# A change to a kernel

A Trainium2 kernel in raw Bass. Each change is traced through the code before it is run; then its result is given, and at the end why.

## The inputs

From the reference program:

~~~python
kernel_name = 'mk_perceiver_d2_seqx_r8_9fe096'
~~~

The reference program's inputs, by name, type and shape:

~~~text
x: float32 [32, 64, 512]
ctx_4096: float32 [32, 128, 512]
L0_xattn_Wq: float32 [1536, 512]
L0_xattn_Wk: float32 [384, 512]
L0_xattn_Wv: float32 [384, 512]
L0_xattn_Wo: float32 [512, 1536]
L0_attn_Wq: float32 [512, 512]
L0_attn_bq: float32 [512]
L0_attn_Wk: float32 [512, 512]
L0_attn_bk: float32 [512]
L0_attn_Wv: float32 [512, 512]
L0_attn_bv: float32 [512]
L0_attn_Wo: float32 [512, 512]
L0_attn_bo: float32 [512]
L0_ffn_gate_w: float32 [512, 8]
L0_ffn_up_w: float32 [512, 1024]
L0_ffn_down_w: float32 [1024, 512]
L0_ffn_fc1_w: float32 [512, 256]
L0_ffn_fc2_w: float32 [256, 512]
L0_ffn_expert_w: float32 [256, 256]
L0_ffn_ln_gamma: float32 [512]
L0_ffn_ln_beta: float32 [512]
L1_xattn_Wq: float32 [512, 4096]
L1_xattn_Wk: float32 [512, 512]
L1_xattn_Wv: float32 [512, 512]
L1_xattn_Wo: float32 [4096, 512]
L1_attn_Wq: float32 [512, 512]
L1_attn_Wk: float32 [512, 128]
L1_attn_Wv: float32 [512, 128]
L1_attn_Wo: float32 [512, 512]
L1_ffn_W: float32 [512, 512]
L1_ffn_b: float32 [512]
~~~

## The kernel

This version passes the check below. Parts that the changes do not touch are left out, as marked.

~~~python
from contextlib import ExitStack
import numpy as np
import concourse.bass as bass
from concourse import mybir
F32 = mybir.dt.float32
BF16 = mybir.dt.bfloat16
ALU = mybir.AluOpType
ACT = mybir.ActivationFunctionType
AX = mybir.AxisListType
P = 128
B, L, D = 32, 64, 512
S = 128
KC = D // P
NT = B * L // P
GB = 4
GT = GB * L // P
NG = B // GB
# ... lines 18 to 20 left out
HI, LO = 0, 1
PASSES = ((HI, HI), (HI, LO), (LO, HI))
PREP_T = 4
XT = 2
# ... lines 25 to 31 left out
        self.fills = [("q", n) for n in range(self.nh // 2)] + [("kc", 0), ("kl", 0), ("vc", 0), ("vl", 0)]
# ... lines 33 to 53 left out
            self.splits = {(6, 0): [0], (6, 1): [1], (6, 2): [2]}
SBIAS = ("bq", "bk", "bv", "bo")
class Self:
    def __init__(self, name, rope):
        self.name, self.rope = name, rope
# ... lines 59 to 65 stand in the diff
        self.nf = len(self.fills)
        self.nqk = self.nf - 2
        self.nrope = 3 if rope else 0
        self.pairs = 8 if rope else 16
class Ffn:
    name = "L0_ffn"
    hidden, lat, experts = 1024, 256, 8
    fills = [("u", 0), ("u", 1), ("u", 2), ("f", 0), ("u", 3), ("e", 0), ("g", 0)]
    nf = len(fills)
    chunks = [("up", 0, 2), ("up", 2, 2), ("fc1", 0, KC), ("gate", 0, KC), ("expert", 0, 2),
              ("fc2", 0, 2), ("down", 0, 4), ("down", 4, 4)]
    need = {"u": 2, "f": 3, "g": 4, "e": 5, "down": 8}
A0 = Self("L0_attn", False)
A1 = Self("L1_attn", True)
# ... lines 80 to 90 left out
STAGES = (X0, A0, F0, X1, A1)
def build(nc, a, out, layers=6):
    ctx = ExitStack()
    with ctx:
        def sb(name, shape, dt):
            return ctx.enter_context(nc.sbuf_tensor(name, shape, dt))
        def sem(name):
            return ctx.enter_context(nc.semaphore(name))
        banks = ctx.enter_context(nc.psum_tensor("bank", [P, 8, 512], F32))
# ... lines 100 to 105 stand in the diff
        neghalf = sb("neghalf", [P, NT], F32)
        credit = sb("credit", [P, 8], F32)
        carrier = sb("carrier", [P, 8], F32)
        scales = sb("scales", [P, 4], F32)
        stats = sb("stats", [P, NT, 6], F32)
        meanvar = sb("meanvar", [P, NT, 2], F32)
        vareps = sb("vareps", [P, NT], F32)
        rstd = sb("rstd", [P, NT], F32)
# ... lines 114 to 116 left out
        xg = sb("xg", [P, 2, GT, 2, KC, P], BF16)
# ... lines 118 to 151 left out
        for c, early, low, mid, late in ((X0, 0, None, None, None), (X1, 12392, 28776, 55872, 59968)):
# ... lines 153 to 193 left out
        w.pT, w.satt = cv([2, 2, KC, 2, P], BF16), cv([GT, 2, KC, P], BF16, 34816)
# ... lines 195 to 206 left out
        w.pT, w.satt = cv([2, 2, KC, 2, P], BF16), cv([GT, 2, KC, P], BF16, 49728)
# ... lines 208 to 238 left out
        sm = {n: sem(n) for n in names}
# ... lines 240 to 320 left out
        def score_view(c, n):
            at = 2 + 2 * (n % 2)
# ... lines 323 to 340 left out
        def cross_slot(c, g, u, last):
            order = []
            def put(what, n, ahead=0):
                if what in ("scores", "exp", "norm", "top"):
                    ahead, n = divmod(n, GB)
                if not (last and g + ahead >= NG):
                    order.append((what, n, g + ahead))
# ... lines 348 to 377 left out
        def swdst(c, part, name, i, n):
            if name in SBIAS:
                t, at = (btop, brows)[part], SBIAS.index(name)
# ... lines 381 to 385 left out
        def self_slot(c, U, u):
            order = []
            if c.rope:
                fills = {0: [(4, 1), (5, 1)], 1: [(6, 1), (7, 1)], 2: [(0, 2), (1, 2)], 3: [(2, 2), (3, 2)]}
            else:
                fills = {0: [(2, 1), (3, 1)], 1: [(4, 1)], 2: [(5, 1), (0, 2)], 3: [(1, 2)]}
            def put(what, n, ahead=0):
                if what not in ("fill", "xg", "low"):
                    ahead, n = divmod(n, UNITS)
                if U + ahead < NG:
                    order.append((c, what, n, U + ahead, (U + ahead) % 2, 0, 0))
# ... lines 397 to 408 stand in the diff
                put("fill", n, ahead)
            put("sum", u + 3)
            if c.rope and u != 1:
                put("low", {2: 0, 3: 1, 0: 2}[u], 1 if u == 0 else 2)
            return order
        ROWS = (("r1", 0), ("r2", 1), ("ra", 2), ("rp", 2), ("r3", 3), ("r4", 4))
        def rows(what, t, s):
            return (None, what, t, s, 0, 0, 0)
        def each(c, what, U=0, ns=range(KC)):
            return [(c, what, n, U, U % 2, 0, U % NG) for n in ns]
# ... lines 419 to 431 left out
        def cross_rest(c):
            ahead = [n for u in (2, 3) for n, _ in c.early[u] + c.late[u]]
            def put(*what):
                return [(c, w, n, U, U % 2, 0, U) for w, n, U in what]
# ... lines 436 to 439 left out
        def self_rest(c, left):
            def put(*what):
                return [(c, w, n, U, U % 2, 0, 0) for w, n, U in what]
            def fill(n, U):
                return [("fill", n, U)] + ([("low", n // 2, U)] if c.fills[n][0] == "r" else [])
            f = [fill(n, U) for n, U in left]
            half = (len(f) + 1) // 2
            return [put(("scores", 0, 0), *f[0], ("sum", 0, 0), *sum(f[1:half], [])),
                    put(("scores", 1, 0), ("top", 0, 0), *f[half], ("sum", 1, 0), *sum(f[half + 1:], [])),
                    put(("scores", 2, 0), ("top", 1, 0), ("sum", 2, 0))]
# ... lines 450 to 457 stand in the diff
            return [(where + 4 * g + (1 if n == 0 else 3), g * GT + n, s) for g in range(NG) for n in range(GT)]
        def lay_rows(slots, finals):
            for at, t, s in finals:
                for k, later in ROWS if s < 5 else ROWS[0:1]:
                    while len(slots) < at + later + 1:
                        slots.append([])
                    slots[at + later].append(rows(k, t, s))
        def weights_in(slots, c, first, at):
            slots[first] += each(c, "load", 0, [0, 1])
            for n, where in enumerate(at):
                slots[where] += each(c, "w", 0, [n])
                if n + 2 < len(c.chunks):
                    slots[where + 1] += each(c, "load", 0, [n + 2])
        def lead(slots, end, c, ahead):
            for where, *what in ahead:
                slots[end + where] += [(c, w, n, U, U % 2, 0, 0) for w, n, U in what]
        def ffn_slot(fills, t):
            U, n = t // GT, t % GT
            fills = fills + [None] * 4
            slot = [rows(k, t - 3, 3) for k in ("ra", "rp") if 3 <= t < NT + 3 and layers > 3] + fills[0:1] + (each(F0, "yn", (t - 1) // GT, [(t - 1) % GT]) if 0 < t <= NT else [])
            slot += fills[1:2] + ([rows("r2", t - 2, 3)] if 1 < t < NT + 2 and layers > 3 else []) + fills[2:3]
            slot += each(F0, "xadd", (t - 1) // GT, [(t - 1) % GT]) if 0 < t <= NT else []
            slot += fills[3:4] + ([rows("r1", t - 1, 3)] if 0 < t <= NT and layers > 3 else [])
            slot += each(F0, "xg", U + 2, [0]) if n == 0 and U + 2 < NG else []
            slot += each(F0, "down", U, [n]) if t < NT else []
            return [e for e in slot if e]
        def middle():
            slots = []
            finals = cross_last(slots, X0)
            if layers > 1:
                end = len(slots) - 1
                weights_in(slots, A0, 2, [4, 8, 12, 16, 19, 20, 21, 22])
                lead(slots, end, A0, [(-8, ("xg", 0, 0)), (-6, ("zero", 0, 0), ("fill", 0, 0)), (-5, ("fill", 1, 0)), (-4, ("xg", 0, 1)),
                                      (-3, ("fill", 2, 0)), (-1, ("fill", 3, 0))])
                slots += self_rest(A0, [(4, 0), (5, 0), (0, 1), (1, 1)])
# ... lines 493 to 510 stand in the diff
                slots += cross_rest(X1)
                for t in (NT, NT + 1, NT + 2):
                    slots[at + t] = ffn_slot([], t) + slots[at + t]
                slots += cross_head(X1, 0, False)
                weights_in(slots, X1, at + 1, [at + 4, at + 6, at + 8, at + 9])
                slots[at + 8] += each(X1, "cin", 0)
                slots[at + 10] += each(X1, "ctx", 0, [0, 1])
                slots[at + 11] += each(X1, "ctx", 0, [2, 3]) + each(X1, "xin", 0, [0]) + each(X1, "cin", 1)
                slots[at + 13] += each(X1, "ctx", 1, [0, 1]) + each(X1, "xin", 1, [0])
                slots[at + 14] += each(X1, "ctx", 1, [2, 3])
                slots[at + 15] += each(X1, "cin", 2)
            lay_rows(slots, [r for r in finals if r[2] < layers])
            if layers > 3:
                for t in range(NT):
                    slots[at + t + 3].append(rows("r3", t, 3))
                    slots[at + t + 4].append(rows("r4", t, 3))
            return slots
        def closing():
            slots = []
# ... lines 530 to 543 stand in the diff
                for where, t, s in finals:
                    if s == 5 and t % PREP_T == PREP_T - 1:
                        while len(slots) < where + 2:
                            slots.append([])
                        slots[where + 1].append((F1, "scales", t // PREP_T, 0, 0, 0, 0))
# ... lines 549 to 564 left out
        def tail_order():
            order = []
# ... lines 567 to 592 left out
        def _(sp):
# ... lines 594 to 601 left out
            def chunk_in(c, n, h=0):
# ... lines 603 to 619 left out
                _, stage = chunk_dst(c, HI, n)
# ... lines 621 to 746 left out
        def _(pool):
# ... lines 748 to 826 left out
            def tail_step(what, n, *_):
                if what == "weights" and n == 1:
                    pool.wait_ge(sm["o_full"], T0[A1]["o_full"])
# ... lines 830 to 841 left out
        def _(act):
            def row_step(what, t, s, *_):
                T = s * NT + t
                if what == "ra":
# ... lines 846 to 848 left out
                    act.activation(xr[:, T % XT, HI], xn[:, T % XT], ACT.Copy).then_inc(sm["xr_hi"], 1)
            def cross(t0, c):
                def step(what, n, U, par, h, g):
                    late = not (isinstance(U, int) and U < 2)
                    if what == "w":
                        if n in c.out_w:
                            act.wait_ge(sm["o_full"], t0["o_full"] + h * NT)
                        w_split_hi(act, c, n, h)
                    elif what == "ctx":
                        if late and n == 0:
                            act.wait_ge(sm["proj_full"], t0["proj_full"] + (U - 2) * c.nf + (c.nf - 1))
                        act.wait_ge(ctx_in[par][n], 8 * t0["ctx"] + (U - par) * 8 + 16)
                        act.activation(xb[c].cT[:, par, HI, n, :], xb[c].cstage[:, par, n, :], ACT.Copy).then_inc(sm["ctx_hi"], 1)
                    elif what == "fill":
                        kind, m = c.fills[n]
                        act.wait_ge(sm["proj_full"], t0["proj_full"] + U * c.nf + (n + 1))
# ... lines 865 to 885 left out
                    elif what == "top":
# ... lines 887 to 889 left out
                        act.activation(xb[c].xpb[:, n % 2, :, 0:KEYS], xb[c].probs[:, n % 2], ACT.Copy).then_inc(sm["top_ok"], 1)
                    elif what == "pv":
                        act.wait_ge(sm["pv_full"], t0["pv_full"] + U * GB + (n + 1))
                        dst = xb[c].att[0:c.hd, n // 2, HI, :].rearrange("p (h t) -> p h t", h=c.nh)[:, :, 64 * (n % 2):64 * (n % 2) + 64]
                        act.activation(dst, pv_ps[0:c.hd, 0:c.nh * L].rearrange("p (h t) -> p h t", h=c.nh), ACT.Copy).then_inc(sm["pv_hi"], 1)
                return step
            def self_(t0, c):
                b = ab[c]
# ... lines 898 to 905 stand in the diff
                        ps = proj_ps[n % 2]
                        F = t0["proj_full"] + U * c.nf + (n + 1)
                        late = not (isinstance(U, int) and U < 2)
                        if kind == "r":
                            w = GT * P * (1 if m == 2 else 2)
                            act.wait_ge(sm["rope_ok"], t0["rope_ok"] + U * c.nrope + (m + 1))
                            rt = rt1[:, 0:w].rearrange("p (c t) -> p c t", t=GT * P)
                        else:
                            act.wait_ge(sm["proj_full"], F)
                            rt = ps[:, 0:2 * GT * P].rearrange("p (c t) -> p c t", t=GT * P)
                        if kind in "qk" and c.rope:
                            w = GT * P * (2 if kind == "q" else 1)
                            act.activation(raw32[:, 0:w], ps[:, 0:w], ACT.Copy).then_inc(sm["proj_hi"], 1)
# ... lines 919 to 927 left out
                        else:
                            if late:
                                act.wait_ge(sm["s_full"], t0["s_full"] + (U - 1) * UNITS)
                            if kind == "k" or m == 2:
                                to = sk[:, par, HI, 0:1, :] if c.rope else sk[:, par, HI, 2 * m:2 * m + 2, :]
                                act.activation(to, rt, ACT.Copy).then_inc(sm["proj_hi"], 1)
                            else:
                                for x in range(2):
                                    e = act.activation(query_io(c, par, HI, m, x), rt.rearrange("p c (b t) -> p c b t", b=GB), ACT.Copy, scale=emask[:, x:x + 1])
# ... lines 937 to 939 left out
                        act.activation(sc[:, n % 2], sc[:, n % 2], ACT.Exp, scale=HD ** -0.5).then_inc(sm["exp_ok"], 1)
                    elif what == "top":
                        act.wait_ge(sm["p_ok"], t0["p_ok"] + U * UNITS + (n + 1))
                        if not (isinstance(U, int) and U == 0 and n < 2):
                            act.wait_ge(pt_in[n % 2], 16 * (t0["pt"] // 2) + U * 32 + 16 * (n // 2))
# ... lines 945 to 951 stand in the diff
                    if what == "w":
                        if n == 0:
                            act.wait_ge(sm["o_full"], T0[A0]["o_full"])
                        if c.chunks[n][0] == "down":
                            act.wait_ge(sm["proj_full"], t0["proj_full"])
                        w_split_hi(act, c, n, 0)
                    elif what == "fill":
# ... lines 959 to 962 left out
                        act.wait_ge(sm["proj_full"], F)
                        if kind == "u":
# ... lines 965 to 968 left out
                            act.activation(hT[par][:, HI, 2 * m:2 * m + 2, :], sq32[:, m % 2].rearrange("p (c t) -> p c t", c=2),
                                           ACT.Copy).then_inc(sm["h_hi"], 1)
                        elif kind == "f":
                            act.activation(fT[:, HI], two, ACT.Copy).then_inc(sm["proj_hi"], 1)
                        elif kind == "e":
                            act.activation(eT[:, par, HI], two, ACT.Copy).then_inc(sm["proj_hi"], 1)
                        else:
                            act.activation(logits, ps[:, 0:8 * GT].rearrange("p (m e) -> p m e", m=GT), ACT.Copy).then_inc(sm["proj_hi"], 1)
                    elif what == "down":
                        N = U * GT + n
                        act.wait_ge(sm["o_full"], t0["o_full"] + N + 1)
                        act.wait_ge(sm["pv_free"], 1 + t0["pv_free"] + N)
                        act.activation(shared, out_ps[:, :], ACT.Copy).then_inc(sm["sh_ok"], 1)
                return step
            program(act, {Cross: cross, Self: self_, Ffn: ffn0, None: row_step, F1: lambda *_: None})
            if layers == 6:
                act.wait_ge(sm["rnd_ok"], 1)
                for what, T in tail_order():
# ... lines 987 to 1000 left out
                    elif what == "turn":
                        act.wait_ge(sm["q_turn"], T + 1)
                        act.activation(xqT[:, T % 2], bank[T % 2][:, 0:KC * P // 2].bitcast(BF16).rearrange("p (k t) -> p k t", k=KC),
                                       ACT.Copy).then_inc(sm["q_evac"], 1)
# ... lines 1005 to 1010 left out
        def _(dve):
            dve.memset(credit[:, 0:1], 0.0).then_inc(sm["proj_free"], 2)
            dve.memset(credit[:, 1:2], 0.0).then_inc(sm["w_free"], 2)
            dve.memset(credit[:, 4:5], 0.0).then_inc(sm["pv_free"], 1)
# ... lines 1015 to 1041 left out
            def cross(t0, c):
                def step(what, n, U, par, h, g):
# ... lines 1044 to 1066 left out
                    elif what == "pv":
                        dve.wait_ge(sm["pv_hi"], t0["pv_hi"] + U * GB + (n + 1))
                        at = [xb[c].att[0:c.hd, n // 2, part, :].rearrange("p (h t) -> p h t", h=c.nh)[:, :, 64 * (n % 2):64 * (n % 2) + 64]
# ... lines 1070 to 1076 left out
            def self_(t0, c):
                b = ab[c]
                sk, sc, satt = b.sk, b.sc, b.satt
                def step(what, n, U, par, h, g):
                    if what == "w":
                        w_split_lo(dve, c, n, 0)
                    elif what == "fill":
# ... lines 1084 to 1087 left out
                        if kind in "qk" and c.rope:
# ... lines 1089 to 1092 left out
                            dve.tensor_tensor(rt1[:, 0:g * L].rearrange("p (g t) -> p g t", g=g), ps[:, 0:g * L].rearrange("p (g t) -> p g t", g=g),
                                              cos.unsqueeze(1).to_broadcast([P, g, L]), ALU.mult).then_inc(sm["proj_free"], 1)
                        elif kind == "r":
                            g = GB * (1 if m == 2 else 2)
                            dve.wait_ge(sm["proj_full"], F)
                            dve.tensor_tensor(rt2[:, 0:g * L].rearrange("p (g t) -> p g t", g=g), ps[:, 0:g * L].rearrange("p (g t) -> p g t", g=g),
                                              sin.unsqueeze(1).to_broadcast([P, g, L]), ALU.mult).then_inc(sm["proj_free"], 1)
# ... lines 1100 to 1107 left out
                        elif kind == "k":
                            dve.wait_ge(sm["proj_hi"], F)
                            dve.tensor_tensor(sk[:, par, LO, 2 * m:2 * m + 2, :], two, sk[:, par, HI, 2 * m:2 * m + 2, :],
                                              ALU.subtract).then_inc(sm["proj_free"], 1)
# ... lines 1112 to 1117 left out
                    elif what == "low":
                        w = GT * P * (1 if n == 2 else 2)
                        dve.wait_ge(sm["proj_hi"], t0["proj_full"] + U * c.nf + (2 * n + 2))
# ... lines 1121 to 1129 left out
                    elif what == "scores":
                        dve.wait_ge(sm["s_full"], t0["s_full"] + U * UNITS + (n + 1))
                        groups = self_ps.rearrange("p r (c k) -> p r c k", k=L)
                        dve.tensor_reduce(smax[:, n % 2], groups, AX.X, ALU.max, negate=True).then_inc(sm["nmax"], 1)
# ... lines 1134 to 1136 left out
                        dve.tensor_tensor(sc[:, n % 2].rearrange("p (r c) k -> p r c k", r=KC), groups,
                                          smax[:, n % 2].rearrange("p (r c) -> p r c", r=KC).unsqueeze(3).to_broadcast([P, KC, KC, L]),
                                          ALU.add).then_inc(sm["shifted"], 1)
                    elif what == "sum":
                        dve.wait_ge(sm["exp_ok"], t0["exp_ok"] + U * UNITS + (n + 1))
                        dve.tensor_reduce(ssum[:, n % 2], sc[:, n % 2], AX.X, ALU.add).then_inc(sm["summed"], 1)
                        dve.wait_ge(sm["summed"], t0["summed"] + U * UNITS + (n + 1))
# ... lines 1144 to 1151 stand in the diff
                return step
            def ffn0(t0, c):
                def step(what, n, U, par, h, g):
                    if what == "w":
                        w_split_lo(dve, c, n, 0)
                    elif what == "fill":
                        kind, m = c.fills[n]
                        ps = proj_ps[(U * c.nf + n) % 2]
                        F = t0["proj_full"] + U * c.nf + (n + 1)
# ... lines 1161 to 1164 left out
                        elif kind == "f":
                            dve.tensor_tensor(fT[:, LO], two, fT[:, HI], ALU.subtract).then_inc(sm["proj_free"], 1)
                        elif kind == "e":
                            dve.tensor_tensor(eT[:, par, LO], two, eT[:, par, HI], ALU.subtract).then_inc(sm["proj_free"], 1)
# ... lines 1169 to 1174 left out
                    elif what == "down":
# ... lines 1176 to 1180 left out
                        dve.scalar_tensor_tensor(out=y32, in0=pv_ps[:, :], scalar=gsum[:, par, n:n + 1], in1=shared,
                                                 op0=ALU.mult, op1=ALU.add).then_inc(sm["pv_free"], 1)
                        dve.wait_ge(sm["pv_free"], 1 + t0["pv_free"] + N + 1)
# ... lines 1184 to 1193 left out
                    elif what == "yn":
# ... lines 1195 to 1197 left out
                        dve.tensor_scalar(yn, y32, ymv[:, 0:1], yrstd, ALU.subtract, ALU.mult).then_inc(sm["y_n"], 1)
# ... lines 1199 to 1264 left out
        def _(pe):
# ... lines 1266 to 1268 left out
            def product(ps, stat, mov, first, last):
                for n, (s, m) in enumerate(PASSES):
                    mm = pe.matmul(ps, stat(s), mov(m), start=first and n == 0, stop=last and n == 2,
                                   skip_group_check=True)
                return mm
            def cross(t0, c):
                hd = c.hd
                wq, wk, wv, wo, cT, att = xb[c].wq, xb[c].wk, xb[c].wv, xb[c].wo, xb[c].cT, xb[c].att
# ... lines 1277 to 1281 left out
                def step(what, n, U, par, h, g):
                    if what == "fill":
# ... lines 1284 to 1288 left out
                        if n == 0:
                            pe.wait_ge(xg_in[par], 8 * GT * t0["xg"] + (U - par) * (8 * GT) + 16 * GT)
                        if kind == "kc":
                            pe.wait_ge(sm["ctx_ok"], t0["ctx_ok"] + U * KC + KC)
                        if kind == "q":
                            for j in range(2):
                                hh = 2 * m + j
                                for k in range(KC):
                                    mm = product(ps[0:hd, j * GB * L:(j + 1) * GB * L],
                                                 lambda s: w(wq, s, k, hh * hd, (hh + 1) * hd),
                                                 lambda s: xg[:, par, :, s, k, :], k == 0, k == KC - 1)
                        elif kind == "kc":
                            for k in range(KC):
                                mm = product(ps[0:hd, :], lambda s: w(wk, s, k, 0, hd), lambda s: cT[:, par, s, k, :],
                                             k == 0, k == KC - 1)
                        elif kind == "kl":
                            for k in range(KC):
                                mm = product(ps[0:hd, 0:GB * L], lambda s: w(wk, s, k, 0, hd),
                                             lambda s: xg[:, par, :, s, k, :], k == 0, k == KC - 1)
                        elif kind == "vc":
                            for b in range(GB):
                                for k in range(KC):
                                    mm = product(ps[:, b * hd:(b + 1) * hd], lambda s: cT[:, par, s, k, b * S:(b + 1) * S],
                                                 lambda s: w(wv, s, k, 0, hd), k == 0, k == KC - 1)
                        else:
                            for t in range(GT):
                                for k in range(KC):
                                    mm = product(ps[:, t * hd:(t + 1) * hd], lambda s: xg[:, par, t, s, k, :],
                                                 lambda s: w(wv, s, k, 0, hd), k == 0, k == KC - 1)
                        mm.then_inc(sm["proj_full"], 1)
                    elif what == "scores":
                        if n == 0:
                            pe.wait_ge(sm["proj_free"], 2 + t0["proj_full"] + U * c.nf + c.nqk)
                        if not (isinstance(U, int) and U == 0 and n < 2):
                            pe.wait_ge(sm["exp_ok"], t0["exp_ok"] + U * GB + (n - 1))
                        for j in range(c.pairs):
                            mm = product(score_view(c, n)[:, j // 2, j % 2, :],
                                         lambda s: q_view(c, par, s)[:, n, 2 * j:2 * j + 2, :].rearrange("p h t -> p (h t)"),
                                         lambda s: xb[c].kT[0:hd, par, s, n, :], True, True)
                        mm.then_inc(sm["s_full"], 1)
                    elif what == "pv":
                        pe.wait_ge(pt_in[n % 2], 16 * (t0["pt"] // 2) + U * 32 + 16 * (n // 2 + 1))
                        if n == 0:
                            pe.wait_ge(sm["proj_free"], 2 + t0["proj_full"] + U * c.nf + c.nf)
                        pe.wait_ge(sm["pv_free"], t0["pv_free"] + U * GB + (n + 1))
# ... lines 1334 to 1337 left out
                        for i, (stat, chunk) in enumerate(terms):
                            mm = pe.matmul(pv_ps[0:hd, 0:m], stat, turned[:, :, chunk, :], start=i == 0, stop=i == 4,
                                           skip_group_check=True)
                        mm.then_inc(sm["pv_full"], 1)
                    elif what == "out":
                        pe.wait_ge(sm["pv_free"], U * GB + t0["pv_free"] + (2 * n + 3))
# ... lines 1344 to 1346 left out
                        if c is X1 and isinstance(U, int) and U == 0 and n == 0:
                            pe.wait_ge(sm["sh_ok"], T0[X1]["sh_ok"])
                        for q_ in range(c.nh):
                            mm = product(out_ps[:, :], lambda s: att[0:hd, n, s, q_ * P:(q_ + 1) * P],
                                         lambda s: wo[0:hd, s, q_ * D:(q_ + 1) * D], q_ == 0, q_ == c.nh - 1)
                        mm.then_inc(sm["o_full"], 1)
                return step
            def self_(t0, c):
# ... lines 1355 to 1361 stand in the diff
                def step(what, n, U, par, h, g):
                    if what == "fill":
                        kind, m = c.fills[n]
                        ps = proj_ps[n % 2]
                        pe.wait_ge(sm["proj_free"], t0["proj_free"] + U * c.nf + (n + 1))
                        if U == 0 and m == 0:
                            weights(kind)
                        if n == 0:
                            pe.wait_ge(xg_in[par], 8 * GT * t0["xg"] + (U - par) * (8 * GT) + 16 * GT)
                        if kind in "qk":
                            w = sw["wq" if kind == "q" else "wk"]
                            for j in range(1 if kind == "k" and c.rope else 2):
                                ch = 2 * m + j
                                for k in range(KC):
                                    mm = product(ps[:, j * GT * P:(j + 1) * GT * P], lambda s: w[:, s, k, ch * P:(ch + 1) * P],
                                                 lambda s: xg[:, par, :, s, k, :], k == 0, k == KC - 1 and c.rope)
                                if not c.rope:
                                    mm = pe.matmul(ps[:, j * GT * P:(j + 1) * GT * P], brows[:, "qk".index(kind), ch * P:(ch + 1) * P],
                                                   row0[:, :].unsqueeze(1).to_broadcast([P, GT, P]), start=False, stop=True,
                                                   skip_group_check=True)
                        elif kind == "r":
                            wd = GT * P * (1 if m == 2 else 2)
                            pe.wait_ge(sm["proj_hi"], t0["proj_hi"] + U * c.nf + n)
                            mm = pe.matmul(ps[:, 0:wd], perm, raw32[:, 0:wd], start=True, stop=True)
                        else:
                            for k in range(KC):
                                mm = product(ps[:, 0:kw], lambda s: xg[:, par, m, s, k, :], lambda s: sw["wv"][:, s, k, 0:kw],
                                             k == 0, k == KC - 1 and c.rope)
                            if not c.rope:
                                mm = pe.matmul(ps[:, :], row0[:, :], brows[:, 2, :], start=False, stop=True, skip_group_check=True)
                        mm.then_inc(sm["proj_full"], 1)
                    elif what == "scores":
# ... lines 1394 to 1403 left out
                        for ch in range(KC):
                            for i, (x, y) in enumerate(PASSES):
                                for r in range(KC):
                                    rows = slice(32 * r, 32 * r + 32)
                                    mm = pe.matmul(self_ps[:, r, ch * L:(ch + 1) * L],
                                                   sq[rows, par, x, ch, 2 * tile + b].rearrange("p e t -> p (e t)"),
                                                   sk[rows, par, y, 0 if c.rope else ch, tok:tok + L],
                                                   start=False, stop=i == 2, skip_group_check=True)
                        mm.then_inc(sm["s_full"], 1)
                    elif what == "pv":
                        tile, b = unit(n)
                        pe.wait_ge(pt_in[n % 2], 16 * (t0["pt"] // 2) + U * 32 + 16 * (n // 2 + 1))
# ... lines 1416 to 1428 stand in the diff
                    elif what == "out":
                        pe.wait_ge(sm["pv_free"], 1 + t0["pv_free"] + U * GT + (n + 1))
                        pe.wait_ge(sm["o_free"], t0["o_free"] + U * GT + (n + 1))
                        if U == 0 and n == 0:
                            weights("o")
                        if c is A1 and layers == 6 and U * GT + n == TERNARY + 1:
                            pe.wait_ge(sm["wm"], 1)
                        for k in range(KC):
                            mm = product(out_ps[:, :], lambda s: satt[:, n, s, k, :], lambda s: sw["wo"][:, s, k, :],
                                         k == 0, k == KC - 1 and c.rope)
                        if not c.rope:
                            mm = pe.matmul(out_ps[:, :], row0[:, :], brows[:, 3, :], start=False, stop=True, skip_group_check=True)
                        mm.then_inc(sm["o_full"], 1)
                return step
            def ffn0(t0, c):
                def step(what, n, U, par, h, g):
                    if what == "fill":
# ... lines 1446 to 1448 left out
                        if U == 0 and m == 0:
                            pe.wait_ge(sm["w_free"], 2 + t0["w_hi"] + c.need[kind])
                        if n == 0:
                            pe.wait_ge(xg_in[par], 8 * GT * t0["xg"] + (U - par) * (8 * GT) + 16 * GT)
                        if kind in "uf":
                            w = fw["up" if kind == "u" else "fc1"]
                            for j in range(2):
                                ch = 2 * m + j
                                for k in range(KC):
                                    mm = product(ps[:, j * GT * P:(j + 1) * GT * P], lambda s: w[:, s, k, ch * P:(ch + 1) * P],
                                                 lambda s: xg[:, par, :, s, k, :], k == 0, k == KC - 1)
                        elif kind == "e":
                            pe.wait_ge(sm["proj_free"], 2 + t0["proj_free"] + U * c.nf + c.fills.index(("f", 0)) + 1)
                            for j in range(2):
                                for k in range(2):
                                    mm = product(ps[:, j * GT * P:(j + 1) * GT * P],
                                                 lambda s: fw["expert"][:, s, k, j * P:(j + 1) * P],
                                                 lambda s: fT[:, s, k, :], k == 0, k == 1)
                        else:
                            for t in range(GT):
                                for k in range(KC):
                                    mm = product(ps[:, 8 * t:8 * t + 8], lambda s: xg[:, par, t, s, k, :], lambda s: fw["gate"][:, s, k, :],
                                                 k == 0, k == KC - 1)
                        mm.then_inc(sm["proj_full"], 1)
                    elif what == "down":
# ... lines 1474 to 1477 left out
                        if N == 0:
                            pe.wait_ge(sm["w_free"], 2 + t0["w_hi"] + c.need["down"])
                            pe.wait_ge(sm["o_free"], 1 + t0["o_free"])
                        for k in range(8):
                            mm = product(out_ps[:, :], lambda s: hT[par][:, s, k, n * P:(n + 1) * P],
                                         lambda s: fw["down"][:, s, k, :], k == 0, k == 7)
                        mm.then_inc(sm["o_full"], 1)
                        pe.wait_ge(sm["pv_free"], t0["pv_free"] + N + 1)
                        for k in range(2):
                            mm = product(pv_ps[:, :], lambda s: eT[:, par, s, k, n * P:(n + 1) * P],
                                         lambda s: fw["fc2"][:, s, k, :], k == 0, k == 1)
                        mm.then_inc(sm["pv_full"], 1)
                return step
            def tail_step(what, n, *_):
                if what == "weights" and n == 2:
                    pe.wait_ge(sm["wsum"], 1)
                    pe.wait_ge(sm["rnd_ok"], 1)
                    pe.wait_ge(sm["o_free"], 1 + T0[A1]["o_free"] + TERNARY + 1)
                    pe.matmul(out_ps[:, 0:1], ones, wabs, start=True, stop=True).then_inc(sm["wsum_ps"], 1)
            program(pe, {Cross: cross, Self: self_, Ffn: ffn0, None: lambda *_: None, F1: tail_step})
            if layers == 6:
# ... lines 1499 to 1502 left out
                for what, T in tail_order():
                    if what == "turn":
# ... lines 1505 to 1507 left out
                        for k in range(KC):
                            mm = pe.transpose(bank[T % 2][:, k * P // 2:(k + 1) * P // 2].bitcast(BF16), xq[:, T % 2, k * P:(k + 1) * P], identb[:, :])
                        mm.then_inc(sm["q_turn"], 1)
                    elif what == "y":
# ... lines 1512 to 1514 left out
                        for k in range(KC):
                            mm = pe.matmul((pv_ps, out_ps)[T % 2][:, :], xqT[:, T % 2, k, :], tw[:, k, :], start=k == 0, stop=k == KC - 1)
# ... lines 1517 to 1528 left out
    low, high = lo_f / l0, hi_f / l0
# ... lines 1530 to 1570 left out
~~~

## The check

Each version is built for the chip and then run in the instruction-level simulator with its race detector on. The run must end, and the outputs must be finite and agree with the reference within bounds. A version can fail by a data race, a semaphore race, a deadlock, NaN or inf, wrong values, a read of memory that it has not written, or a refusal by the build. The simulator fills memory that was never written with NaN and refuses most reads of bytes that still belong to an earlier tile.

## Change 1, to the kernel above

~~~diff
--- before.py
+++ after.py
@@ -59,7 +59,7 @@
         self.kvc = 1 if rope else KC
         if rope:
             self.fills = [("q", 0), ("r", 0), ("q", 1), ("r", 1), ("k", 0), ("r", 2), ("v", 0), ("v", 1)]
-            self.chunks = [("wq", 0, KC), ("wk", 0, KC), ("wv", 0, KC), ("wo", 0, KC)]
+            self.chunks = [("wo", 0, KC), ("wq", 0, KC), ("wk", 0, KC), ("wv", 0, KC)]
         else:
             self.fills = [("q", 0), ("q", 1), ("k", 0), ("k", 1), ("v", 0), ("v", 1)]
             self.chunks = [("wq", 0, KC), ("wk", 0, KC), ("wv", 0, KC), ("wo", 0, KC)] + [(n, 0, 1) for n in SBIAS]
@@ -100,6 +100,7 @@
         bank = [banks[:, i, :] for i in range(8)]
         proj_ps, score_ps, turn_ps, pv_ps, out_ps = bank[0:2], bank[2:4], bank[4:6], bank[6], bank[7]
         self_ps = banks[:, 2:6, 0:4 * L]
+        self_pv = [bank[6].rearrange("p (x m) -> p x m", x=2), banks[:, 2:4, 4 * L:8 * L]]
         scratch = [nc.dram_tensor(f"xn_scratch{i}", (NT, P, 2, KC, P), BF16).ap() for i in range(2)]
         X = sb("X", [P, NT, D], F32)
         identf = sb("identf", [P, P], F32)
@@ -397,12 +398,10 @@
             if u == 0:
                 put("xg", 0, 2)
             put("pv", u)
-            if u % 2:
-                put("pve", u // 2)
             put("fill", *fills[u][0])
-            t = U * GT + u // 2 - 1
-            if u % 2 == 0 and t >= 0:
-                order.append((c, "out", t % GT, t // GT, t // GT % 2, 0, 0))
+            t = U * GT + (u + 1) // 2 - (2 if u % 2 else 1)
+            if t >= 0:
+                order.append((c, "out" if u % 2 else "pve", t % GT, t // GT, t // GT % 2, 0, 0))
             put("top", u + 2)
             put("scores", u + 3)
             for n, ahead in fills[u][1:]:
@@ -450,8 +449,8 @@
         def self_stage(slots, c):
             where, s = len(slots), STAGES.index(c) + 1
             slots += [self_slot(c, U, u) for U in range(NG) for u in range(UNITS)]
-            slots.append([(c, "out", GT - 1, NG - 1, (NG - 1) % 2, 0, 0)])
-            return [(where + 2 * t + 2, t, s) for t in range(NT)]
+            slots += [[(c, what, GT - 1, NG - 1, (NG - 1) % 2, 0, 0)] for what in ("pve", "out")]
+            return [(where + 2 * t + 3, t, s) for t in range(NT)]
         def cross_last(slots, c):
             where, s = len(slots), STAGES.index(c) + 1
             slots += cross_head(c, KV - 1, True)
@@ -493,18 +492,19 @@
                 at = len(slots)
                 finals += self_stage(slots, A0)
             if layers > 2:
-                end = len(slots) - 2
+                end = len(slots) - 3
                 weights_in(slots, F0, at - 9, [at - 2, at - 1, at + 6, at + 10, at + 14, at + 18, end - 1, end])
                 lead(slots, end, F0, [(-7, ("xg", 0, 0)), (-5, ("fill", 0, 0)), (-4, ("fill", 1, 0)), (-3, ("xg", 0, 1), ("fill", 2, 0)),
                                       (-2, ("fill", 3, 0)), (-1, ("fill", 4, 0)), (0, ("fill", 5, 0), ("fill", 6, 0), ("norms", 0, 0))])
-                at = len(slots) - 1
-                last = slots.pop()
+                at = len(slots) - 2
+                (out,), (pve,) = slots.pop(), slots.pop()
                 for t in range(NT):
                     U, n = t // GT, t % GT
                     fills = each(F0, "fill", U + 1, (range(0, 4), range(4, 7))[n]) if U + 1 < NG else []
                     if U + 1 == NG and layers > 3:
                         fills = each(X1, "fill", 0, range(4 * n, 4 * n + 4))
-                    slots.append((last if t == 0 else []) + ffn_slot(fills, t))
+                    slot = ffn_slot(fills, t)
+                    slots.append([pve] + slot[0:2] + [out] + slot[2:] if t == 0 else slot)
                 if layers == 3:
                     slots.append(ffn_slot([], NT))
             if layers > 3:
@@ -530,14 +530,15 @@
             finals = cross_last(slots, X1)
             if layers > 4:
                 end = len(slots) - 1
-                weights_in(slots, A1, end - 17, [end - 6, end - 5, end - 5, end - 3])
-                lead(slots, end, A1, [(-8, ("xg", 0, 0)), (-6, ("zero", 0, 0)), (-4, ("xg", 0, 1), ("fill", 0, 0)), (-3, ("fill", 1, 0), ("low", 0, 0)),
-                                      (-2, ("fill", 2, 0), ("fill", 3, 0), ("low", 1, 0)), (-1, ("fill", 4, 0), ("fill", 5, 0), ("low", 2, 0))])
-                slots += self_rest(A1, [(6, 0), (7, 0), (0, 1), (1, 1), (2, 1), (3, 1)])
+                weights_in(slots, A1, end - 17, [end - 9, end - 8, end - 6, end - 5])
+                lead(slots, end, A1, [(-9, ("xg", 0, 0)), (-6, ("zero", 0, 0)), (-5, ("fill", 0, 0)), (-4, ("xg", 0, 1), ("fill", 1, 0), ("low", 0, 0)),
+                                      (-3, ("fill", 2, 0), ("fill", 3, 0), ("low", 1, 0)), (-2, ("fill", 4, 0), ("fill", 5, 0), ("low", 2, 0)),
+                                      (-1, ("fill", 6, 0)), (0, ("fill", 7, 0))])
+                slots += self_rest(A1, [(0, 1), (1, 1), (2, 1), (3, 1)])
                 at = len(slots)
                 finals += self_stage(slots, A1)
                 if layers > 5:
-                    for n, where in enumerate((4, 8, 11, 13)):
+                    for n, where in enumerate((4, 8, 12, 14)):
                         slots[at + where].append((F1, "weights", n, 0, 0, 0, 0))
             lay_rows(slots, [r for r in finals if r[2] < layers])
             if layers > 5:
@@ -898,8 +899,8 @@
                 sk, sc, pb, satt = b.sk, b.sc, b.pb, b.satt
                 def step(what, n, U, par, h, g):
                     if what == "w":
-                        if c is A1 and n == 0:
-                            act.wait_ge(sm["proj_full"], t0["proj_full"])
+                        if c is A1:
+                            act.wait_ge(sm["proj_full"], t0["proj_full"] - (0 if n > 1 else 4))
                         w_split_hi(act, c, n, 0)
                     elif what == "fill":
                         kind, m = c.fills[n]
@@ -945,7 +946,7 @@
                         act.activation(pb[:, n % 2, HI], sc[:, n % 2].rearrange("p g k -> p (g k)"), ACT.Copy).then_inc(sm["top_ok"], 1)
                     elif what == "pve":
                         act.wait_ge(sm["pv_full"], t0["pv_full"] + U * UNITS + 2 * (n + 1))
-                        act.activation(satt[:, n, HI], pv_ps[:, :].rearrange("p (c t) -> p c t", c=KC), ACT.Copy).then_inc(sm["pv_hi"], 1)
+                        act.activation(satt[:, n, HI].rearrange("p (x e) t -> p x (e t)", x=2), self_pv[n], ACT.Copy).then_inc(sm["pv_hi"], 1)
                 return step
             def ffn0(t0, c):
                 def step(what, n, U, par, h, g):
@@ -1144,8 +1145,8 @@
                         dve.reciprocal(sinv[:, n % 2], ssum[:, n % 2]).then_inc(sm["rinv_ok"], 1)
                     elif what == "pve":
                         dve.wait_ge(sm["pv_hi"], t0["pv_hi"] + U * GT + (n + 1))
-                        dve.tensor_tensor(satt[:, n, LO], pv_ps[:, :].rearrange("p (c t) -> p c t", c=KC), satt[:, n, HI],
-                                          ALU.subtract).then_inc(sm["pv_free"], 1)
+                        hi, lo = [satt[:, n, part].rearrange("p (x e) t -> p x (e t)", x=2) for part in (HI, LO)]
+                        dve.tensor_tensor(lo, self_pv[n], hi, ALU.subtract).then_inc(sm["pv_free"], 1)
                     elif what == "out":
                         dve.wait_ge(sm["o_full"], t0["o_full"] + U * GT + (n + 1))
                         dve.tensor_tensor(xtile(U * GT + n), out_ps[:, :], xtile(U * GT + n), ALU.add).then_inc(sm["o_free"], 1)
@@ -1355,7 +1356,7 @@
                 kw = c.kvc * P
                 b_ = ab[c]
                 sw, sq, sk, vx, pT, satt = b_.sw, b_.sq, b_.sk, b_.vx, b_.pT, b_.satt
-                need = {k: n + 1 for n, k in enumerate("qkvo")}
+                need = {name[1]: n + 1 for n, (name, _, _) in enumerate(c.chunks)}
                 def weights(kind):
                     if kind in need:
                         pe.wait_ge(sm["w_free"], 2 + t0["w_hi"] + (need[kind] if c.rope else len(c.chunks)))
@@ -1416,13 +1417,13 @@
                         if n == 0:
                             pe.wait_ge(sm["proj_free"], 2 + t0["proj_free"] + U * c.nf + c.nf)
                         if b == 0:
-                            pe.wait_ge(sm["pv_free"], t0["pv_free"] + U * GT + (tile + 1))
+                            pe.wait_ge(sm["pv_free"], t0["pv_free"] + max(1, U * GT + tile))
                         for x in range(2):
                             for e in range(2):
                                 for i, (sv, sp_) in enumerate(PASSES):
                                     for r in range(KC):
                                         at = (0 if c.rope else x * 8) + 2 * r + e
-                                        mm = pe.matmul(pv_ps[32 * r:32 * r + 32, (2 * x + e) * P + b * L:(2 * x + e) * P + (b + 1) * L],
+                                        mm = pe.matmul(self_pv[tile][32 * r:32 * r + 32, x, e * P + b * L:e * P + (b + 1) * L],
                                                        vx[:, par, tile, sv, b, at, :], pT[:, n % 2, sp_, r, x, e * L:(e + 1) * L],
                                                        start=i == 0, stop=i == 2, skip_group_check=True)
                         mm.then_inc(sm["pv_full"], 1)
~~~

### Trace

1. The diff, in order.
- A1 chunks become wo, wq, wk, wv.
- `self_pv` is new: tile 0 is bank 6 viewed as [P, 2, 256], tile 1 is columns 256..511 of banks 2 and 3.
- `self_slot`: `pve` moves to even slots and `out` to odd slots.
- `self_stage`: two closing slots, and finals at `2 * t + 3`.
- `middle`: `end`, `at` and the two popped entries are adapted.
- `closing`: A1 weights, fills and F1 weights are moved.
- ACT `w`: the `proj_full` wait is changed.
- ACT and DVE `pve`: they read `self_pv[n]` and write `satt`.
- PE `need` follows the chunks.
- PE `pv`: a looser `pv_free` wait and a new output.

2. Chunks and `need`. For A1, `name[1]` gives o=1, q=2, k=3, v=4, matching the new order. For A0 the bias names overwrite the letters, but the wait takes `len(c.chunks)` when `c.rope` is false. Kind `r` is not in the dictionary and waits for no weight. The map holds.

3. Slot arithmetic.
- u=0: t = 2U-1, `pve` of the previous tile 1.
- u=1: t = 2U+1-2 = 2U-1, its `out`.
- u=2: t = 2U, `pve` of tile 0.
- u=3: t = 2U, its `out`.

So `pve` t sits at slot 2t+2 and `out` t at 2t+3. At t = NT-1 = 15 these are slots 32 and 33, the two appended slots. Finals at 2t+3 agree.

4. Can `satt` be overwritten too early? `pve` t writes `satt[:, t%2]`. Its last reader is `out` t-2, at slot 2t-1. ACT waits for `pv_full` of both units of t, the second of which PE issues at slot 2t+1, after that `out`. The skill's TensorE page says matmuls complete in program order, so this closes.

5. Are the `pv_free` counts right? The credit gives 1, so `pve` k done reads t0+k+2.
- Tile 0, U=0 waits t0+1, which earlier work and the credit meet.
- Tile 0, U=1 waits t0+2: `pve` 0 done, the last reader of bank 6.
- Tile 1, U=0 waits t0+1.
- Tile 1, U=1 waits t0+3: `pve` 1 done, the last reader of the upper halves.
- Tile 1, U=7 waits t0+15: `pve` 13 done.

Each same-buffer reuse is covered. Each awaited `pve` lies in an earlier slot, so this wait forms no cycle.

6. Shapes. `satt[:, n, HI]` is [P, 4, 128], regrouped to [P, 2, 256]. Both entries of `self_pv` have that shape. The matmul slice `e * P + b * L` reaches at most 128+64+64 = 256 columns. Each matmul slice of tile 1 stays in 256..511 of one bank, disjoint by byte from `self_ps`, columns 0..255. ACT and DVE may read fp32 PSUM, and DVE has only one PSUM input here.

7. Do the `start=i == 0` matmuls into banks 2 and 3 ruin a score sum? They clear bits for the bank and quadrant r, not data. PE issues a whole score step before or after a whole `pv` step, and each `pv` group ends before its quadrant and bank see another start. The lines that open a score step (1394 to 1403) are left out. The printed `start=False` passes overwrite where the bits are clear and add where the opening lines have set them. No open sum is visibly lost.

8. Who else touches banks 2 and 3 while PE writes tile 1? Take A0, U=1. Slot 1 on PE ends with `put("scores", u + 3)`, that is scores of unit 4 (unit 0 of the next U), writing `banks[:, 2:6, 0:4 * L]`. Slot 1 fills are `[(4, 1)]`, so no fill follows. Slot 2 begins with `pv` 2, tile 1, b=0, writing banks 2 and 3. DVE reads those banks after `s_full`: `tensor_reduce(smax[:, n % 2], groups, ...)`, then the `tensor_tensor` that ends in `shifted`.

9. Does a wait before `pv` 2 cover those DVE reads?
- `pt_in[0]` wants the turned probabilities of unit 2. Their `top` was placed at slot 0 and depends on unit 2's scores, not on unit 4's.
- The `proj_free` wait applies only for n == 0.
- `pv_free` wants t0+3, met by `pve` 1, placed at slot 0 of this U, before DVE reaches unit 4's scores.

The `pv` branch is printed in full and has no wait on `shifted` or `exp_ok`. PE can write columns 256..511 of bank 2 while DVE reads columns 0..255 of it.

10. Could the disjoint columns save it? The Trainium skill's PSUM page states that a TensorE write and a VectorE read on one bank and quadrant collide even at disjoint columns, and that guarding must go by bank × quadrant. DVE reads all 128 partitions, and `pv` writes quadrants 32r for r 0..3, so the quadrants match. Before the change `pv_ps` was bank 6 alone, which scores never touch.

11. For A1, slot 1 adds fill `(7, 1)` after scores 4. Its `proj_free` wait is t0+8U+8, met once fill 5 is freed; fill 6 is DVE's work before the score reads. It does not cover `shifted` of unit 4 either.

12. The opposite direction: ACT and DVE read `self_pv[1]` in `pve` at slot 0 of the next U. PE writes scores 3 of that U in the same slot, after `pv` 0 and a fill. The waits opening scores are left out, so this pair remains unresolved.

13. The middle. `[pve] + slot[0:2] + [out] + slot[2:]` puts `pve` 15 and `out` 15 before `down` 0. `down` 0 waits for t0 + 1 of `pv_free`, with t0 including A0's 16, so `pve` 15 is done. Bank 6 is not in danger, as tile 15 sits in banks 2 and 3.

14. A1 weights. ACT waits for X1's `proj_full` less 4 for the first two chunks, when all q fills are done, and for all of it afterwards. The overlaid addresses are left out, so nothing more can be settled.

15. Weighing. Indices, counts and buffer reuse close. What stays open is step 9: the tile 1 matmuls and the DVE score reads share banks 2 and 3 in the same quadrants with no ordering wait. That forecasts a PSUM bank conflict. The doubt is whether the detector judges by bank or only by bytes, since the bytes are disjoint.

Verdict before the run: it fails with a data race (chance of passing: 40 in 100).

### Result

The version failed with a data race.

~~~text
PsumBankConflict: PSUM bank conflict (core 0): DVE READ(bank) and the earlier PE WRITE(bank) both use PSUM bank 2, partitions 0-31, and nothing orders them: the earlier instruction is PE instruction #7408 and engine DVE is only synchronized with PE instructions through #7387.
Prior Instruction I-23716 :  PE Matmult out=[dt.float32@bank_set+1408:[[4096, 32], [1, 64]]] in=[dt.bfloat16@arena_set+28736:[[71808, 128], [1, 64]], dt.bfloat16@arena_set+15392:[[71808, 128], [1, 32]]] start_tensor_calc=False stop_tensor_calc=True tile_size=(128, 32) tile_position=(0, 0) 
Current Instruction I-13058 : DVE TensorReduce wait:S[s_full]>=134 out=[dt.float32@arena_set+34616:[[35904, 128], [1, 16]]] in=[dt.float32@bank_set+1024:[[4096, 128], [512, 4], [64, 4], [1, 64]]] op=AluOpType.max axis=AxisListType.X negate=True  update:S[nmax]++1
~~~

## Trying a fix

Steps 8 to 10 found it: PE #7408 writes offset 1408, column 384 of bank 2 (`self_pv[1]`, x=0, e=1, b=0), while DVE's score `tensor_reduce` reads from 1024, synchronized only through #7387. Tile 1 needs a bank scores never touch; bank 7 serves if each `out` follows its tile's bank.

~~~diff
--- before.py
+++ after.py
@@ -101,5 +101,5 @@
         proj_ps, score_ps, turn_ps, pv_ps, out_ps = bank[0:2], bank[2:4], bank[4:6], bank[6], bank[7]
         self_ps = banks[:, 2:6, 0:4 * L]
-        self_pv = [bank[6].rearrange("p (x m) -> p x m", x=2), banks[:, 2:4, 4 * L:8 * L]]
+        self_pv = [bank[i].rearrange("p (x m) -> p x m", x=2) for i in (6, 7)]
         scratch = [nc.dram_tensor(f"xn_scratch{i}", (NT, P, 2, KC, P), BF16).ap() for i in range(2)]
         X = sb("X", [P, NT, D], F32)
@@ -1150,5 +1150,5 @@
                     elif what == "out":
                         dve.wait_ge(sm["o_full"], t0["o_full"] + U * GT + (n + 1))
-                        dve.tensor_tensor(xtile(U * GT + n), out_ps[:, :], xtile(U * GT + n), ALU.add).then_inc(sm["o_free"], 1)
+                        dve.tensor_tensor(xtile(U * GT + n), bank[6 + n][:, :], xtile(U * GT + n), ALU.add).then_inc(sm["o_free"], 1)
                 return step
             def ffn0(t0, c):
@@ -1419,4 +1419,5 @@
                         if b == 0:
                             pe.wait_ge(sm["pv_free"], t0["pv_free"] + max(1, U * GT + tile))
+                            pe.wait_ge(sm["o_free"], t0["o_free"] + max(1, U * GT + tile))
                         for x in range(2):
                             for e in range(2):
@@ -1436,8 +1437,8 @@
                             pe.wait_ge(sm["wm"], 1)
                         for k in range(KC):
-                            mm = product(out_ps[:, :], lambda s: satt[:, n, s, k, :], lambda s: sw["wo"][:, s, k, :],
+                            mm = product(bank[6 + n][:, :], lambda s: satt[:, n, s, k, :], lambda s: sw["wo"][:, s, k, :],
                                          k == 0, k == KC - 1 and c.rope)
                         if not c.rope:
-                            mm = pe.matmul(out_ps[:, :], row0[:, :], brows[:, 3, :], start=False, stop=True, skip_group_check=True)
+                            mm = pe.matmul(bank[6 + n][:, :], row0[:, :], brows[:, 3, :], start=False, stop=True, skip_group_check=True)
                         mm.then_inc(sm["o_full"], 1)
                 return step
@@ -1495,4 +1496,5 @@
                     pe.wait_ge(sm["rnd_ok"], 1)
                     pe.wait_ge(sm["o_free"], 1 + T0[A1]["o_free"] + TERNARY + 1)
+                    pe.wait_ge(sm["pv_free"], 1 + T0[A1]["pv_free"] + TERNARY + 2)
                     pe.matmul(out_ps[:, 0:1], ones, wabs, start=True, stop=True).then_inc(sm["wsum_ps"], 1)
             program(pe, {Cross: cross, Self: self_, Ffn: ffn0, None: lambda *_: None, F1: tail_step})
~~~

`out` t reuses its tile's bank after `pve` t, under the old `pv_free` wait; tile t+2 enters only after `out` t is freed, an earlier slot, so no cycle follows. The sum of `wabs` shares bank 7 with a live tile, hence its added wait. Step 12's pair vanishes too. Risks: the likely TERNARY of 4, left-out `o_free` credits, and faults in the moved A1 weights that this one hid. A pass is more likely than not. Chance of passing: 70 in 100.

The patched version deadlocked.

~~~text
DeadlockException: Deadlock detected!
simulate(): machine quiescent with 55 timeline(s) still parked — deadlock:
  core 0 I-13701: parked on SemWait { wait: SyncWait { sync_type: semaphore, id: 107, ant_name: Some("ln_stat"), wait_mode: sem_ge_imm, wait_value: Some(49), wait_reg: None }, receive_overhead_ns: 7 }
  core 0 I-13703: parked on DeviceAcquire { device: Engine { engine: DVE, component: WAIT_STAGE }, role: OTHER, parts: DeviceParts { mask: 65535, mode: 0 } }
  core 0 I-13706: parked on DeviceAcquire { device: Engine { engine: DVE, component: WAIT_STAGE }, role: OTHER, parts: DeviceParts { mask: 65535, mode: 0 } }
  core 0 I-1570: parked on SemWait { wait: SyncWait { sync_type: semaphore, id: 101, ant_name: Some("xr_lo"), wait_mode: sem_ge_imm, wait_value: Some(47), wait_reg: None }, receive_overhead_ns: 0 }
[cut]
~~~

### A second try, on top of the first

The first cause stands: the bank conflict is gone, and a deadlock that it hid shows. The message, which is cut, has I-13701 parked at DVE's WAIT_STAGE on `ln_stat` 49. With `T = s * NT + t`, 49 likely belongs to T=48, F0's tile 0. `ffn_slot(fills, 1)` holds its `r1`. The changed `2 * t + 3` gives A0's tile 15 (T=47) `where + 33`, the same slot `at + 1`, and `lay_rows` appends its `r1` behind. T=48's `r1` likely waits for a count that includes T=47's, queued behind it on DVE. The later row steps are reversed too. But the merge puts `out` 15 in slot `at`, so the repair lays its rows from `at`; other tiles keep `2 * t + 3`. `xr_lo` 47 is likely a consequence.

~~~diff
--- before.py
+++ after.py
@@ -499,4 +499,5 @@
                 at = len(slots) - 2
                 (out,), (pve,) = slots.pop(), slots.pop()
+                finals[-1] = (at, *finals[-1][1:])
                 for t in range(NT):
                     U, n = t // GT, t % GT
~~~

`finals[-1]` is A0's tile 15, so its `r1`, `r2`, `ra`/`rp`, `r3` and `r4` fall at `at` to `at + 4`, each ahead of the same step of T=48 and behind tile 14's; `out` 15 still comes first in slot `at`. The slots then match those before the change. A1 has no merge, so it needs no such line. What remains is A1: its moved weights over left-out addresses, and the bank 7 sum. A pass is likelier than not. Chance of passing: 70 in 100.

The patched version passed the check.

The run bears out both repairs together: bank 7 for tile 1, and A0's tile 15 rows from `at`. The patch cures both faults (not run on a chip). Given up: `pv` t+2 also waits for `out` t, and the sum in `wsum_ps` for a `pve`.

"I-13701 parked at DVE's WAIT_STAGE" is false: it is on a SemWait; I-13703 and I-13706 are at WAIT_STAGE. The row-step waits and TERNARY 4 were guessed from left-out lines.

## Why change 1 failed

The deciding rule for the first fault is in the message and the Trainium skill's PSUM page: guard by bank and quadrant, not by address. Before the change `pv` wrote bank 6 alone, which self scores never touch, so these lines needed no wait on DVE's score reads.

The second fault has a rule of order: steps on one queue that each wait for their own place in one running count must be queued in the order of that count, or a wait can stand ahead of the increment that it needs on the same queue. The old `2 * t + 2` gave A0's last tile the slot into which `middle` merges its `out`. The new form left that merge one slot ahead of the rows.

By the PSUM page a chip could be harmed by the first fault too: where the two accesses coincide, the pair raises `PSUM_COLLISION` and colliding reads mostly return wrong data (not run).

The trace in hindsight. The forecast of a bank conflict was right; steps 8 to 10 decided it.

Step 3's "Finals at 2t+3 agree" fails for A0's tile 15: `middle` moves its `out` to slot `at`, while its finals stayed at `at + 1`. Step 13 checked that merge for `pv_free` and banks but not for the order of the rows, so the deadlock went unseen. Step 15's "Indices, counts and buffer reuse close" does not hold for the rows of that tile.

The result settles step 15's doubt: the checker judges by bank. Step 12, the opposite direction, rested on left-out lines and was not tested; the patched version lacks that pair, since `pve` for tile 1 reads bank 7. Step 7's question falls away with it. Step 14's A1 weights passed in the patched version, but their left-out addresses were not tested alone.

To carry over. When a second buffer is placed in the unused columns of a PSUM bank, list every other engine's accesses to that bank and quadrant, and find a wait ordering each against the new writes and reads, even where no byte overlaps. When a change shifts slots, recheck the places where two stages' slots are merged.
